# A change to a kernel

A Trainium2 kernel in raw Bass. Each change is traced through the code before it is run; then its result is given, and at the end why.

## The inputs

From the reference program:

~~~python
kernel_name = 'mk_perceiver_d1_seqx_r4_f44c73'
~~~

The reference program's inputs, by name, type and shape:

~~~text
x: float32 [16, 64, 512]
ctx_512: float32 [16, 1601, 128]
L0_xattn_Wq: float32 [512, 512]
L0_xattn_Wkv_expand: float32 [1024, 128]
L0_xattn_Wout: float32 [512, 512]
L0_attn_q_a_w: float32 [192, 512]
L0_attn_q_a_ln_w: float32 [192]
L0_attn_q_b_w: float32 [5120, 192]
L0_attn_kv_a_w: float32 [192, 512]
L0_attn_kv_a_ln_w: float32 [128]
L0_attn_kv_b_w: float32 [5120, 128]
L0_attn_o_w: float32 [512, 1280]
L0_ffn_gate_w: float32 [64, 512]
L0_ffn_gate_up_proj: float32 [64, 512, 384]
L0_ffn_down_proj: float32 [64, 192, 512]
L0_ffn_shared_gate_w: float32 [384, 512]
L0_ffn_shared_up_w: float32 [384, 512]
L0_ffn_shared_down_w: float32 [512, 384]
~~~

## The kernel

This version passes the check below. Parts that the changes do not touch are left out, as marked.

~~~python
from contextlib import ExitStack
import numpy as np
import concourse.bass as bass
from concourse import mybir
B, SQ, D = 16, 64, 512
TOK = B * SQ
P = 128
NT = TOK // P
KD = D // P
XH, XD, XL = 16, 32, 128
MH, DN, DR, DV = 20, 192, 64, 64
QR, KL = 192, 128
E, TOPK, CAP, FI = 64, 6, 128, 192
SI = 2 * FI
H3 = FI // 3
R = 4
ROWS = TOK + CAP
NEG = -1.0e30
FLOOR = -3.0e38
C_ID, C_MASK, C_BEFORE, C_IOTA, C_ONES = 0, 128, 256, 384, 512
C_COS, C_SIN, C_TOK = 640, 704, 768
C_SPARE, C_EPS5, C_EPS6, C_HEAD, C_COLS = 776, 777, 778, 779, 784
def constant_table():
# ... lines 24 to 35 left out
    cos, sin = np.cos(emb), np.sin(emb) * sign
    c[:, C_COS:C_COS + DR] = np.tile(cos, (2, 1))
    c[:, C_SIN:C_SIN + DR] = np.tile(sin, (2, 1))
    c[:, C_TOK:C_TOK + NT] = P * np.arange(NT)[None, :] + p[:, None] + 1
    c[:, C_SPARE] = TOK + 1 + p
    c[:, C_HEAD:C_HEAD + 4] = p[:, None] // XD == np.arange(4)[None, :]
    c[:, C_EPS5] = 1e-5
    c[:, C_EPS6] = 1e-6
    return c
def attend(units, before):
    o = []
    for u in range(len(units) + 3):
        o.extend(before.get(u, []))
        for lag, kind in enumerate("SRTA"):
            if 0 <= u - lag < len(units):
                o.append((kind,) + units[u - lag])
    return o
def second_and_next(t, cross=True, start=True):
    def job(*names, at=t):
        return [("job", n, at) for n in names]
    def norm(n, at):
        return [("stat", n, at)], [("norm", n, at)]
    b = [(("B", k), t) for k in range(MH // 4)]
    a = [(("A", k), t + 1) for k in range(XH // 4)]
    if cross:
        units = [a[0], a[1], b[0], b[1], a[2], b[2], a[3], b[3], b[4]]
        before = {1: job("aT"), 2: job("v2_0", "r0", "l0"), 3: job("v2_1", "l1"), 4: job("v2_2"),
                  5: job("r1", "l2"), 6: [], 7: job("l3"), 8: job("r2", "l4")}
        if start:
            before[0] = [("ctx", "ctx", t + 2)]
            before[3] = norm("ln1", t + 2)[0] + before[3]
            before[4] = norm("ln1", t + 2)[1] + before[4]
    else:
        units = b
        before = {0: job("aT", "v2_0", "r0", "l0"), 1: job("v2_1", "l1"), 2: job("v2_2", "r1", "l2"),
                  3: job("l3"), 4: job("r2", "l4")}
    o = attend(units, before)
    o = o[:-3]
    last = [("T",) + b[4], ("A",) + b[3], ("A",) + b[4]]
    if start:
        o += job("k", "v", "xT", at=t + 2)
    if cross:
        stat, end = norm("ln2", t + 1)
        o += job("o", at=t + 1) + stat + last[:2] + end + last[2:] + job("x2T", at=t + 1)
    else:
        o += last
    stat, end = norm("ln3", t)
    o += job("o2") + stat
    if cross:
        o += job("a", at=t + 1)
    o += end
    if start:
        o += job("q", at=t + 2)
    return o + job("x3T")
def first_steps():
    def job(*names, at=0):
        return [("job", n, at) for n in names]
    o = [("stat", "ln1", 0), ("norm", "ln1", 0), ("ctx", "ctx", 0)] + job("k", "v", "xT", "q")
    o += attend([(("A", k), 0) for k in range(XH // 4)],
                {1: [("stat", "ln1", 1), ("norm", "ln1", 1), ("ctx", "ctx", 1)], 3: job("M0"), 4: job("M1"), 5: job("M2"), 6: job("M3", "M4")})
    o += job("M5", "M6", "M7") + job("k", "v", "xT", at=1) + job("o") + [("stat", "ln2", 0), ("norm", "ln2", 0)] + job("x2T", "M8")
    return o + job("a") + job("q", at=1) + job("M9")
REPEATS = 3
FIRST = first_steps()
LOOP = second_and_next(0) + second_and_next(1)
LAST = second_and_next(6, start=False) + second_and_next(7, cross=False, start=False)
ALL = FIRST + [(k, n, t + 2 * i) for i in range(REPEATS) for k, n, t in LOOP] + LAST
NTH = {kind: {(n, t): c for c, (n, t) in enumerate((n, t) for k, n, t in ALL if k == kind)} for kind in ("job", "S")}
PER_LOOP = {kind: sum(k == kind for k, _, _ in LOOP) for kind in ("job", "S")}
NJOBS, NUNITS = len(NTH["job"]), len(NTH["S"])
assert PER_LOOP["job"] % 2 == 0 and PER_LOOP["S"] % 6 == 0
def nth(kind, name, i, t):
    if type(i) is int:
        return NTH[kind][name, t + 2 * i]
    n = [NTH[kind][name, t + 2 * k] - k * PER_LOOP[kind] for k in range(REPEATS)]
    assert min(n) == max(n), (name, t, n)
    return n[0]
def build(nc, x, ctxT, consts, wqT, wkvT, woutT, waT, lnq, lnkv, wqb, wqrT, wkb, wvbT, woT,
          gateT, gate_up, down, sgT, suT, sdT, out):
    fp32, u32 = mybir.dt.float32, mybir.dt.uint32
    ALU, ACT, AX = mybir.AluOpType, mybir.ActivationFunctionType, mybir.AxisListType
    hold = ExitStack()
    with hold:
        x3n_rows = nc.dram_tensor("x3n_rows", [ROWS, D], fp32).ap()
        sums = nc.dram_tensor("sums", [ROWS, D], fp32).ap()
        def sb(name, shape, dt=fp32):
            return hold.enter_context(nc.sbuf_tensor(name, shape, dt))
# ... lines 123 to 125 left out
        small = sb("small", [P, 64])
        ARENA = 43700
        arena = sb("arena", [P, ARENA])
        used = [0]
        def take(*shape):
            n = int(np.prod(shape))
            v = arena[:, used[0]:used[0] + n]
            used[0] += n
            assert used[0] <= ARENA, used
            if len(shape) == 2:
                v = v.rearrange("p (a b) -> p a b", b=shape[1])
            elif len(shape) == 3:
                v = v.rearrange("p (a b c) -> p a b c", b=shape[1], c=shape[2])
            return v
# ... lines 140 to 143 left out
        xn2, x2T = take(D), take(KD, P)
        dead_at_last_tile = used[0]
        M0, M1 = take(MH, KL), take(MH, KL)
# ... lines 147 to 150 left out
        krz = take(2, P)
# ... lines 152 to 173 left out
        chosen_by, before, rank_of = take(NT, E), take(NT, E), take(NT * TOPK)
# ... lines 175 to 180 left out
        LN = ("ln1", "ln2", "ln3")
        stat = small[:, 0:6]
# ... lines 183 to 191 left out
        def bank_pair(name):
            return [hold.enter_context(nc.psum_tensor(f"{name}{k}", [P, 512], fp32)) for k in range(2)]
        job_bank, s_bank, t_bank, a_bank = (bank_pair(n) for n in ("job_bank", "s_bank", "t_bank", "a_bank"))
        PER = {}
        def sem(name, per=0):
            s = hold.enter_context(nc.semaphore(name))
            PER[name] = per
            return s, name
        def at(s, i, k):
            return i * PER[s[1]] + k
        def tiles(i, t):
            return i * 2 + (t + 1)
        def units(name, i, t, behind=0):
            n = nth("S", name, i, t) + 1 - behind
            return n if type(i) is int else i * PER_LOOP["S"] + n
        def wait_unit(eng, s, name, i, t, behind=0):
            if nth("S", name, i, t) + 1 > behind:
                eng.wait_ge(s[0], units(name, i, t, behind))
        loaded = {n: sem(f"loaded_{n}") for n in (
            "consts", "ctx", "x0", "x1", "wkv", "wq", "qkb0", "qkb1", "wout", "wa", "qr0", "qr1",
# ... lines 212 to 214 left out
        ctx_ready = sem("ctx_ready")
        ln_var, ln_std, ln_done = ({n: sem(f"{what}_{n}") for n in LN} for what in ("ln_var", "ln_std", "ln_done"))
        rms_sum, rms_std = sem("rms_sum"), sem("rms_std")
        zeros_ready = sem("zeros_ready")
        kz_ready = sem("kz_ready")
        scores_ready, masked_ready = sem("scores_ready"), sem("masked_ready")
# ... lines 221 to 226 left out
        zero_ready, spare_stored = sem("zero_ready"), sem("spare_stored")
        def bank_of(i, name, t):
            return job_bank[nth("job", name, i, t) % 2]
        def jobs(i, n):
            return n // 2 + 1 if type(i) is int else i * (PER_LOOP["job"] // 2) + (n // 2 + 1)
        def wait_filled(eng, i, name, t):
            n = nth("job", name, i, t)
            eng.wait_ge(filled[n % 2][0], jobs(i, n))
        def wait_copied(eng, i, *names, free_for=None):
            latest = {}
            if free_for is not None:
                n = nth("job", free_for[0], i, free_for[1]) - 2
                latest[n % 2] = n
            for name, t in names:
                n = nth("job", name, i, t)
                latest[n % 2] = max(n, latest.get(n % 2, n))
            for slot, n in sorted(latest.items()):
                if n >= 0:
                    eng.wait_ge(copied[slot][0], jobs(i, n))
        JOBS_IN = [(NJOBS + 1) // 2, NJOBS // 2]
        def residual(i, t):
            return x_all[:, t] if type(i) is int else x_all[:, bass.ds(i * 2 + t, 1), :].rearrange("p o d -> p (o d)")
        def tokens(i, t):
            return slice(t * P, (t + 1) * P) if type(i) is int else bass.ds(i * (2 * P) + t * P, P)
        def all_steps(eng, do):
            for kind, name, t in FIRST:
                do(0, kind, name, t)
            with eng.Fori(0, REPEATS) as i:
                for kind, name, t in LOOP:
                    do(i, kind, name, t)
            for kind, name, t in LAST:
                do(0, kind, name, t)
# ... lines 259 to 280 left out
        def _(sp):
            sp.sem_inc(rows_gone[0], 1)
            xt = x.rearrange("(t p) d -> p t d", p=P)
            sp.dma_start(cst[:], consts).then_inc(loaded["consts"][0], 16)
            sp.dma_start(x_all[:, 0:2], xt[:, 0:2]).then_inc(loaded["x0"][0], 16)
            sp.dma_start(ctxT_all, ctxT).then_inc(loaded["ctx"][0], 16)
            sp.dma_start(WkvT, wkvT).then_inc(loaded["wkv"][0], 16)
            sp.dma_start(WqT, wqT.rearrange("(k p) n -> p k n", p=P)).then_inc(loaded["wq"][0], 16)
            for c in range(2):
                h = slice(c * MH // 2, (c + 1) * MH // 2)
                for dst, src in ((wqb0[:, h], wqb[0:P, h]), (wkb0[:, h], wkb[0:P, h]),
                                 (wqb1[0:DN - P, h], wqb[P:DN, h]), (wkb1[0:DN - P, h], wkb[P:DN, h])):
                    sp.dma_start(dst, src).then_inc(loaded[f"qkb{c}"][0], 16)
            for name, dst, src in (
                    ("wout", WoutT, woutT.rearrange("(k p) n -> p k n", p=P)),
                    ("wa", WaT, waT.rearrange("(k p) n -> p k n", p=P)),
                    ("lnq0", lnq0, lnq[0:P]), ("lnq1", lnq1[0:QR - P], lnq[P:QR]), ("lnkv", lnk, lnkv),
                    ("wvb", WvbT, wvbT), ("qr0", WqrT0, wqrT[0:P]), ("qr1", WqrT1[0:QR - P], wqrT[P:QR]),
                    ("x1", x_all[:, 2:NT], xt[:, 2:NT])):
                sp.dma_start(dst, src).then_inc(loaded[name][0], 16)
            wait_filled(sp, 0, "M9", 0)
            sp.dma_start(WoT, woT.rearrange("(k p) n -> p k n", p=P)).then_inc(loaded["wo"][0], 16)
            def step(i, kind, name, t):
                if (kind, name) == ("norm", "ln3"):
                    sp.wait_ge(ln_done["ln3"][0], tiles(i, t))
                    rows = x3n_rows[tokens(i, t), :]
                    sp.dma_start(rows, xn3).then_inc(rows_stored[0], 16)
                    sp.wait_ge(rows_stored[0], 16 * (t + 1) if type(i) is int else i * 32 + 16 * (t + 1))
                    sp.sem_inc(rows_gone[0], 1)
                if (kind, name, t) == ("job", "x3T", NT - 2) and type(i) is int:
                    wait_copied(sp, 0, ("a", NT - 1), ("x3T", NT - 2))
                    sp.dma_start(WgT, gateT.rearrange("(k p) n -> p k n", p=P)).then_inc(loaded["gate"][0], 16)
                    sp.dma_start(WsgT, sgT.rearrange("(k p) n -> p k n", p=P)).then_inc(loaded["sg"][0], 16)
                    sp.dma_start(WsuT, suT.rearrange("(k p) n -> p k n", p=P)).then_inc(loaded["su"][0], 16)
                    sp.dma_start(WsdT, sdT.rearrange("(k p) n -> p k n", p=P)).then_inc(loaded["sd"][0], 16)
            all_steps(sp, step)
            for k in range(2):
                sp.wait_ge(copied[k][0], JOBS_IN[k])
            def load_expert(i, r):
                e = i * R + r
                sp.dma_start(wgu[:, r], gate_up[bass.ds(e, 1)].rearrange("o (k p) n -> p (o k) n", p=P)).then_inc(w_loaded[r][0], 16)
                rows = down[bass.ds(e, 1)].rearrange("o (f m) n -> m (o f) n", m=3)
                for m in range(3):
                    dst = wd1[0:H3, r] if m == 2 else wd0[m * H3:(m + 1) * H3, r]
                    sp.dma_start(dst, rows[m]).then_inc(w_loaded[r][0], 16)
            for r in range(R):
                load_expert(0, r)
            for h in range(2):
                sp.wait_ge(down_added[0], (h + 1) * NT // 2)
                sp.dma_start(sums[h * TOK // 2:(h + 1) * TOK // 2].rearrange("(t p) d -> p t d", p=P),
                             x_all[:, h * NT // 2:(h + 1) * NT // 2]).then_inc(sums_stored[0], 16)
            with sp.Fori(1, E // R) as i:
                for r in range(R):
                    sp.wait_ge(eo_filled[0], i * R + (r + 1 - R))
                    load_expert(i, r)
            sp.wait_ge(added[0], 16 * E)
            sp.dma_start(out, sums[0:TOK]).then_inc(out_stored[0], 16)
            sp.wait_ge(out_stored[0], 16)
        @block.gpsimd
        def _(pool):
            def stand():
                nc.gpsimd.tensor_tensor(small[:, 61:62], eps5, eps5, ALU.add)
            pool.memset(x3nT[:, 0, 0:D], 0.0).then_inc(zero_ready[0], 1)
            pool.wait_ge(zero_ready[0], 1)
            pool.dma_start(x3n_rows[TOK:ROWS], x3nT[:, 0, 0:D]).then_inc(spare_stored[0], 16)
            pool.dma_start(sums[TOK:ROWS], x3nT[:, 0, 0:D]).then_inc(spare_stored[0], 16)
            pool.wait_ge(spare_stored[0], 32)
            pool.wait_ge(loaded["consts"][0], 16)
            pool.wait_ge(loaded["ctx"][0], 16)
            nc.gpsimd.memset(krz, 0.0).then_inc(zeros_ready[0], 1)
            pool.wait_ge(zeros_ready[0], 1)
            def step(i, kind, name, t):
                if kind == "ctx":
                    if t + (type(i) is not int) > 0:
                        wait_filled(pool, i, "v", t - 1)
                        if type(i) is not int:
                            stand()
                    nc.gpsimd.tensor_copy(ctx_cur, ctxT_all[:, tokens(i, t)]).then_inc(ctx_ready[0], 1)
                elif kind == "S" and name[0] == "A":
                    hg = name[1]
                    if hg == 0:
                        wait_copied(pool, i, ("k", t))
                    if hg == 0:
                        wait_unit(pool, scores_ready, name, i, t, behind=1)
                    elif hg >= 2:
                        wait_unit(pool, scores_ready, ("A", hg - 2), i, t)
                    nc.gpsimd.tensor_tensor(
                        kz[:, hg % 2], kT[:, hg].unsqueeze(1).to_broadcast([P, 4, P]),
                        cst[:, C_HEAD:C_HEAD + 4].unsqueeze(2).to_broadcast([P, 4, P]), ALU.mult).then_inc(kz_ready[0], 1)
                elif kind == "R":
                    n = nth("S", name, i, t)
                    wait_unit(pool, rden_ready, name, i, t)
                    nc.gpsimd.tensor_tensor(
                        probs[:, n % 3], probs[:, n % 3], rden[:, n % 3, :].unsqueeze(2).to_broadcast([P, 4, P]),
                        ALU.mult).then_inc(norm_done[0], 1)
            all_steps(pool, step)
            pool.wait_ge(choice_ready[0], 1)
            for t in range(NT):
                nc.gpsimd.tensor_scalar(
                    pair[:, t * TOPK:(t + 1) * TOPK, 0], choice[:, t * TOPK:(t + 1) * TOPK],
                    cst[:, C_TOK + t:C_TOK + t + 1], None, ALU.mult)
# ... lines 382 to 385 left out
            def rows_in_place(dst, e, n):
                nc.gpsimd.tensor_copy(dst, row_of[:, bass.ds(e, 1)]).then_inc(rows_copied[0], 1)
                pool.wait_ge(rows_copied[0], n + 1)
                stand()
            def gather(i, r, n):
                pool.wait_ge(gx_turned[0], i * R + (r + 1 - R))
                rows_in_place(gather_rows[:, r:r + 1], i * R + r, n)
                nc.gpsimd.indirect_dma_start(
                    gx[:, r], None, x3n_rows, bass.IndirectOffsetOnAxis(gather_rows[:, r:r + 1], 0)
                ).then_inc(gx_loaded[r][0], 16)
            def add(i, r, n):
                pool.wait_ge(eo_ready[0], at(eo_ready, i, r + 1))
                rows_in_place(add_rows[:, r:r + 1], i * R + r, n)
                nc.gpsimd.indirect_dma_start(
                    sums, bass.IndirectOffsetOnAxis(add_rows[:, r:r + 1], 0), eo[:, r], None,
                    compute_op=ALU.add).then_inc(added[0], 16)
            pool.wait_ge(rows_known[0], 1)
            pool.wait_ge(rows_stored[0], 16 * NT)
            for r in range(R):
                nc.gpsimd.indirect_dma_start(
                    gx[:, r], None, x3n_rows, bass.IndirectOffsetOnAxis(row_of[:, r:r + 1], 0)
                ).then_inc(gx_loaded[r][0], 16)
            pool.wait_ge(sums_stored[0], 32)
            with pool.Fori(0, E // R - 1) as i:
                for r in range(R):
                    add(i, r, i * 2 * R + 2 * r)
                    gather(i + 1, r, i * 2 * R + 2 * r + 1)
                    pool.wait_ge(added[0], at(added, i, 16 * (r + 1)))
            for r in range(R):
                add(E // R - 1, r, (E // R - 1) * 2 * R + r)
                pool.wait_ge(added[0], at(added, E // R - 1, 16 * (r + 1)))
        @block.scalar
        def _(act):
            act.wait_ge(loaded["consts"][0], 16)
            def step(i, kind, name, t):
                def to(dst, src=None):
                    wait_filled(act, i, name, t)
                    n = nth("job", name, i, t)
                    return nc.scalar.copy(dst, job_bank[n % 2][:, :] if src is None else src).then_inc(copied[n % 2][0], 1)
                def flat(v):
                    return v.rearrange("p a b -> p (a b)")
                if kind == "stat":
                    act.wait_ge(ln_var[name][0], tiles(i, t))
                    nc.scalar.activation(std[name], mv[name][:, 1:2], ACT.Sqrt, bias=eps5).then_inc(ln_std[name][0], 1)
                elif kind == "S":
                    n, scale = nth("S", name, i, t), (float(DN + DR) if name[0] == "B" else float(XD)) ** -0.5
                    wait_unit(act, masked_ready, name, i, t)
                    wait_unit(act, pT_ready, name, i, t, behind=3)
                    for j in range(4):
                        last = nc.scalar.activation(
                            probs[:, n % 3, j], masked[:, n % 2, j], ACT.Exp, bias=nmx[:, n % 3, j:j + 1],
                            scale=scale, accum_out=den[:, n % 3, j:j + 1])
                    last.then_inc(exp_done[0], 1)
                elif kind == "A":
                    n, hg = nth("S", name, i, t), name[1]
                    wait_unit(act, av_ready, name, i, t)
                    if name[0] == "B":
                        last = nc.scalar.copy(c2T[:, 2 * hg:2 * hg + 2], a_bank[n % 2][:, 0:2 * P].rearrange("p (a b) -> p a b", b=P))
                    else:
                        last = nc.scalar.copy(cT[:, hg], a_bank[n % 2][:, 0:P])
                    last.then_inc(av_copied[0], 1)
                elif kind == "job":
                    if name[0] == "M":
                        n, m = nth("job", name, i, t), int(name[1])
                        bank = job_bank[n % 2][:, :].rearrange("p (a b c) -> p a b c", a=2, c=P)
                        wait_filled(act, i, name, t)
                        nc.scalar.copy(M0[:, 2 * m:2 * m + 2], bank[:, 0])
                        nc.scalar.copy(M1[0:QR - P, 2 * m:2 * m + 2], bank[0:QR - P, 1]).then_inc(copied[n % 2][0], 1)
                    elif name == "k":
                        to(flat(kT))
                    elif name == "x2T":
                        to(flat(x2T))
                    elif name == "a":
                        bank = bank_of(i, name, t)
                        wait_filled(act, i, name, t)
                        nc.scalar.activation(junk[:, 0:QR], bank[:, 0:QR], ACT.Square, accum_out=ss[:, 0:1])
                        nc.scalar.activation(junk[:, QR:QR + KL], bank[:, QR:QR + KL], ACT.Square, accum_out=ss[:, 1:2]).then_inc(rms_sum[0], 1)
                        act.wait_ge(rms_sum[0], tiles(i, t))
                        nc.scalar.activation(rms[:, 0:1], ss[:, 0:1], ACT.Sqrt, bias=eps6, scale=1.0 / QR)
                        nc.scalar.activation(rms[:, 1:2], ss[:, 1:2], ACT.Sqrt, bias=eps6, scale=1.0 / KL).then_inc(rms_std[0], 1)
                    elif name in ("v2_0", "v2_1"):
                        m = int(name[3])
                        to(v2[:, m * 512:(m + 1) * 512])
                    elif name == "v2_2":
                        to(v2[:, 1024:MH * DV], bank_of(i, name, t)[:, 0:MH * DV - 1024])
                    elif name[0] == "r":
                        m = int(name[1])
                        w = min(4, MH // 2 - 4 * m)
                        to(flat(qr[:, 4 * m:4 * m + w]), bank_of(i, name, t)[:, 0:w * P])
                    elif name[0] == "l" and int(name[1]) % 2 == 0:
                        m = int(name[1])
                        to(flat(ql[:, 4 * m:4 * m + 4]))
                    elif name == "x3T":
                        to(x3nT[:, :, tokens(i, t)], bank_of(i, name, t)[:, :].rearrange("p (k t) -> p k t", t=P))
            all_steps(act, step)
            for n in range(2):
                act.wait_ge(gate_filled[0], n + 1)
                nc.scalar.copy(lgT[0:E, n * 512:(n + 1) * 512], job_bank[n][0:E, :]).then_inc(gate_copied[0], 1)
            for n in range(2 * (SI // P)):
                act.wait_ge(up_filled[0], n + 1)
                if n >= 2:
                    act.wait_ge(up_done[0], n - 1)
                nc.scalar.activation(silu_s[:, n % 2], [s_bank, t_bank][n % 2][0][:, :], ACT.Silu).then_inc(up_silu[0], 1)
                if n == 0:
                    act.wait_ge(lg_shifted[0], 1)
                    nc.scalar.activation(ex, lg, ACT.Exp).then_inc(lg_exp[0], 1)
            act.wait_ge(table_filled[0], 1)
            nc.scalar.copy(silu_e[:, 0, 0:P], a_bank[1][:, 0:P]).then_inc(table_copied[0], 1)
            def expert(i, r):
                act.wait_ge(gx_turned[0], at(gx_turned, i, r + 1))
                act.wait_ge(gu_filled[0], i * R + max(r - 1, 0) if type(i) is int and i == 0 else i * R + (r - 1))
                nc.scalar.copy(gxT[:, r % 2], t_bank[r % 2][:, :]).then_inc(gxT_copied[0], 1)
                act.wait_ge(gu_filled[0], at(gu_filled, i, r + 1))
                act.wait_ge(hid_ready[0], i * R + max(r - 1, 0) if type(i) is int and i == 0 else i * R + (r - 1))
                nc.scalar.activation(silu_e[0:H3, r % 2], s_bank[r % 2][0:H3, 0:3 * P], ACT.Silu).then_inc(silu_done[0], 1)
            act.wait_ge(table_turned[0], 1)
            for r in range(R):
                expert(0, r)
            with act.Fori(1, E // R) as i:
                for r in range(R):
                    expert(i, r)
        @block.vector
        def _(dve):
            for n in ("consts", "x0"):
                dve.wait_ge(loaded[n][0], 16)
            dve.wait_ge(zeros_ready[0], 1)
            def links_of(kind, name):
                return 2 if (kind, name) == ("job", "a") else int(kind in ("stat", "norm", "S"))
            links = [0]
            LINKS_PER_LOOP = sum(links_of(k, n) for k, n, _ in LOOP)
            FIRST_LINKS = sum(links_of(k, n) for k, n, _ in FIRST)
            scale_of = {"A": float(XD) ** -0.5, "B": float(DN + DR) ** -0.5}
            def step(i, kind, name, t):
                in_loop = type(i) is not int
                def chained(ins):
                    links[0] += 1
                    ins.then_inc(dve_chain[0], 1)
                    dve.wait_ge(dve_chain[0], i * LINKS_PER_LOOP + links[0] if in_loop else links[0])
                def stand():
                    if in_loop:
                        nc.vector.memset(small[:, 60:61], 0.0)
                def to(dst, src=None):
                    wait_filled(dve, i, name, t)
                    n = nth("job", name, i, t)
                    nc.vector.tensor_copy(dst, job_bank[n % 2][:, :] if src is None else src).then_inc(copied[n % 2][0], 1)
                def flat(v):
                    return v.rearrange("p a b -> p (a b)")
                if kind == "stat":
                    if name != "ln1":
                        wait_copied(dve, i, ("o" if name == "ln2" else "o2", t))
                    stand()
                    chained(nc.vector.bn_stats(stat, residual(i, t)))
                    stand()
                    nc.vector.bn_aggr(mv[name], stat).then_inc(ln_var[name][0], 1)
                elif kind == "norm":
                    dve.wait_ge(ln_std[name][0], tiles(i, t))
                    chained(nc.vector.reciprocal(rstd[name], std[name]))
                    if name == "ln3":
                        dve.wait_ge(rows_gone[0], tiles(i, t))
                    dst = {"ln1": xn1, "ln2": xn2, "ln3": xn3}[name]
                    nc.vector.tensor_scalar(dst, residual(i, t), mv[name][:, 0:1], rstd[name],
                                            ALU.subtract, ALU.mult).then_inc(ln_done[name][0], 1)
                elif kind == "S":
                    n = nth("S", name, i, t)
                    wait_unit(dve, scores_ready, name, i, t)
                    stand()
                    for j in range(4):
# ... lines 553 to 561 left out
                elif kind == "T":
                    n = nth("S", name, i, t)
                    wait_unit(dve, pT_ready, name, i, t)
                    wait_unit(dve, av_ready, name, i, t, behind=2)
                    nc.vector.tensor_copy(flat(probsT[:, n % 2]), t_bank[n % 2][:, :]).then_inc(pT_copied[0], 1)
                elif kind == "job":
# ... lines 568 to 580 left out
                    elif name == "a":
                        kr = bank[:, QR + KL:QR + KL + DR]
                        cos, sin, h = cst[:, C_COS:C_COS + DR], cst[:, C_SIN:C_SIN + DR], DR // 2
                        dve.wait_ge(rms_sum[0], tiles(i, t))
                        nc.vector.tensor_tensor(rot1, kr, cos, ALU.mult)
                        nc.vector.tensor_tensor(rot2[:, 0:h], kr[:, h:DR], sin[:, 0:h], ALU.mult)
                        chained(nc.vector.tensor_tensor(rot2[:, h:DR], kr[:, 0:h], sin[:, h:DR], ALU.mult))
                        for c in range(2):
                            nc.vector.tensor_tensor(an[:, QR + KL + c * DR:QR + KL + (c + 1) * DR], rot1, rot2, ALU.add)
                        dve.wait_ge(rms_std[0], tiles(i, t))
                        chained(nc.vector.reciprocal(rrms, rms))
                        nc.vector.tensor_scalar(an[:, 0:QR], bank[:, 0:QR], rrms[:, 0:1], None, ALU.mult)
                        nc.vector.tensor_scalar(an[:, QR:QR + KL], bank[:, QR:QR + KL], rrms[:, 1:2], None, ALU.mult).then_inc(copied[slot][0], 1)
                    elif name == "aT":
                        wait_filled(dve, i, name, t)
                        nc.vector.tensor_scalar(qc0, bank[:, 0:P], lnq0, None, ALU.mult)
                        nc.vector.tensor_scalar(qc1[0:QR - P], bank[0:QR - P, P:2 * P], lnq1[0:QR - P], None, ALU.mult)
                        nc.vector.tensor_scalar(klT, bank[:, 2 * P:3 * P], lnk, None, ALU.mult)
                        nc.vector.tensor_copy(krz[0:DR, 0], bank[0:DR, 3 * P:4 * P])
                        nc.vector.tensor_copy(krz[DR:2 * DR, 1], bank[DR:2 * DR, 3 * P:4 * P]).then_inc(copied[slot][0], 1)
            for kind, name, t in FIRST:
                step(0, kind, name, t)
            assert links[0] == FIRST_LINKS
            for n in ("lnq0", "lnq1", "lnkv", "x1"):
                dve.wait_ge(loaded[n][0], 16)
            with dve.Fori(0, REPEATS) as i:
                for kind, name, t in LOOP:
                    step(i, kind, name, t)
            links[0] = FIRST_LINKS + REPEATS * LINKS_PER_LOOP
            for kind, name, t in LAST:
                step(0, kind, name, t)
            count = [0]
            def link(ins):
                count[0] += 1
                ins.then_inc(route_chain[0], 1)
                dve.wait_ge(route_chain[0], count[0])
            def bc8(v8):
                return v8.unsqueeze(2).to_broadcast([P, NT, E])
            def shared_product(n):
                m, half = n % (SI // P), n // (SI // P)
                dve.wait_ge(up_silu[0], n + 1)
                nc.vector.tensor_tensor(hidT[:, m, half * 512:(half + 1) * 512], silu_s[:, n % 2],
                                        [s_bank, t_bank][n % 2][1][:, :], ALU.mult).then_inc(up_done[0], 1)
# ... lines 624 to 676 left out
            def expert(i, r):
                dve.wait_ge(silu_done[0], at(silu_done, i, r + 1))
                dve.wait_ge(eo_filled[0], i * R + max(r - 1, 0) if type(i) is int and i == 0 else i * R + (r - 1))
                g = silu_e[0:H3, r % 2].rearrange("p (m t) -> p m t", t=P)
                u = s_bank[r % 2][H3:2 * H3, 0:3 * P].rearrange("p (m t) -> p m t", t=P)
                nc.vector.tensor_tensor(hid_e[0:H3, r % 2].rearrange("p (m t) -> p m t", t=P), g[:, 0:3:2], u[:, 0:3:2], ALU.mult)
                nc.vector.tensor_tensor(hid_e[H3:2 * H3, r % 2, 0:P], g[:, 1], u[:, 1], ALU.mult).then_inc(hid_ready[0], 1)
            def output(i, r):
                dve.wait_ge(eo_filled[0], at(eo_filled, i, r + 1))
                if not (type(i) is int and i == 0):
                    dve.wait_ge(added[0], 16 * (i * R + (r + 1 - R)))
                e = i * R + r
                w = idx_w[:, 1, bass.ds(e, 1)] if type(i) is not int else idx_w[:, 1, e:e + 1]
                nc.vector.tensor_scalar(eo[:, r], job_bank[r % 2][:, :], w, None, ALU.mult).then_inc(eo_ready[0], 1)
# ... lines 691 to 700 left out
        def _(pe):
            mm = nc.tensor.matmul
            met = set()
            def loads(*names):
                for n in names:
                    if n not in met:
                        met.add(n)
                        pe.wait_ge(loaded[n][0], 16 * (4 if n[:3] == "qkb" else 1))
            def job(i, name, t):
                n = nth("job", name, i, t)
                bank, slot = job_bank[n % 2], n % 2
                def ready(*names):
                    wait_copied(pe, i, *((m, t) for m in names), free_for=(name, t))
                if name[0] == "M":
                    m = int(name[1])
                    loads("qkb0", *(("qkb1",) if 2 * m + 1 >= MH // 2 else ()))
                    ready()
                    for a, (r0, rn) in enumerate(((0, P), (P, QR - P))):
                        for b in range(2):
                            h = 2 * m + b
                            o = bank[0:rn, (2 * a + b) * P:(2 * a + b + 1) * P]
                            mm(o, wqb0[:, h, r0:r0 + rn], wkb0[:, h], start=True, stop=False)
                            last = mm(o, wqb1[0:DN - P, h, r0:r0 + rn], wkb1[0:DN - P, h], start=False, stop=True)
                elif name == "k":
                    loads("wkv", "ctx")
                    ready()
                    pe.wait_ge(ctx_ready[0], tiles(i, t))
                    for m in range(KD):
                        last = mm(bank[:, m * P:(m + 1) * P], WkvT[:, m * P:(m + 1) * P], ctx_cur, start=True, stop=True)
                elif name == "v":
                    ready()
                    last = mm(bank[:, :], ctx_cur, WkvT[:, D:2 * D], start=True, stop=True)
                elif name in ("xT", "x2T", "x3T"):
                    ln, src = {"xT": ("ln1", xn1), "x2T": ("ln2", xn2), "x3T": ("ln3", xn3)}[name]
                    ready()
                    pe.wait_ge(ln_done[ln][0], tiles(i, t))
                    for k in range(KD):
                        last = nc.tensor.transpose(bank[:, k * P:(k + 1) * P], src[:, k * P:(k + 1) * P], ident)
                elif name == "q":
                    loads("wq")
                    ready("xT")
                    for m in range(KD):
                        for k in range(KD):
# ... lines 744 to 768 left out
                        mm(o, WqrT0[:, m * P:(m + 1) * P], qc0, start=True, stop=False)
                        last = mm(o, WqrT1[0:QR - P, m * P:(m + 1) * P], qc1[0:QR - P], start=False, stop=True)
                elif name[0] == "l":
                    ready("aT")
                    for j in range(4):
                        h, o = 4 * int(name[1]) + j, bank[:, j * P:(j + 1) * P]
                        mm(o, M0[:, h], qc0, start=True, stop=False)
                        last = mm(o, M1[0:QR - P, h], qc1[0:QR - P], start=False, stop=True)
                elif name == "o2":
                    ready()
                    wait_unit(pe, av_copied, ("B", MH // 4 - 1), i, t)
                    for k in range(MH // 2):
                        last = mm(bank[:, :], c2T[:, k], WoT[:, k], start=k == 0, stop=k == MH // 2 - 1)
                last.then_inc(filled[slot][0], 1)
            def step(i, kind, name, t):
                if kind == "job":
                    job(i, name, t)
                elif kind == "S":
                    n, (which, hg) = nth("S", name, i, t), name
                    wait_unit(pe, masked_ready, name, i, t, behind=2)
                    if which == "B":
                        wait_copied(pe, i, (f"l{hg}", t), (f"r{hg // 2}", t))
                        for j in range(4):
                            o, h = s_bank[n % 2][:, j * P:(j + 1) * P], 4 * hg + j
                            mm(o, ql[:, h], klT, start=True, stop=False)
                            last = mm(o, qr[:, h // 2], krz[:, h % 2], start=False, stop=True)
                    else:
                        if hg == 0:
                            wait_copied(pe, i, ("q", t))
                        pe.wait_ge(kz_ready[0], t * 4 + hg + 1 if type(i) is int else i * 8 + (t * 4 + hg + 1))
                        last = mm(s_bank[n % 2][:, :], qT[:, hg], kz[:, hg % 2].rearrange("p a b -> p (a b)"), start=True, stop=True)
                    last.then_inc(scores_ready[0], 1)
                elif kind == "T":
                    n = nth("S", name, i, t)
                    wait_unit(pe, norm_done, name, i, t)
                    wait_unit(pe, pT_copied, name, i, t, behind=2)
                    for j in range(4):
                        last = nc.tensor.transpose(t_bank[n % 2][:, j * P:(j + 1) * P], probs[:, n % 3, j], ident)
                    last.then_inc(pT_ready[0], 1)
                elif kind == "A":
                    n, (which, hg) = nth("S", name, i, t), name
                    wait_unit(pe, pT_copied, name, i, t)
                    wait_unit(pe, av_copied, name, i, t, behind=2)
                    if name == ("A", 0):
                        wait_copied(pe, i, ("v", t))
                    elif name == ("B", 0):
                        wait_copied(pe, i, *((f"v2_{c}", t) for c in range(3)))
                    for j in range(4):
                        h = 4 * hg + j
                        if which == "B":
                            o = a_bank[n % 2][DV * (j % 2):DV * (j % 2) + DV, j // 2 * P:j // 2 * P + P]
                            last = mm(o, v2[:, h * DV:(h + 1) * DV], probsT[:, n % 2, j], start=True, stop=True)
                        else:
                            last = mm(a_bank[n % 2][XD * j:XD * (j + 1), 0:P], v[:, h * XD:(h + 1) * XD],
                                      probsT[:, n % 2, j], start=True, stop=True)
                    last.then_inc(av_ready[0], 1)
            pe.wait_ge(loaded["consts"][0], 16)
            for kind, name, t in FIRST:
                step(0, kind, name, t)
            for n in ("wvb", "qr0", "qr1", "wo"):
                pe.wait_ge(loaded[n][0], 16)
            with pe.Fori(0, REPEATS) as i:
                for kind, name, t in LOOP:
                    step(i, kind, name, t)
            for kind, name, t in LAST:
                step(0, kind, name, t)
            for k in range(2):
                pe.wait_ge(copied[k][0], JOBS_IN[k])
            pe.wait_ge(loaded["gate"][0], 16)
            for n in range(2):
                for k in range(KD):
# ... lines 840 to 845 left out
            last.then_inc(logits_ready[0], 1)
            pe.wait_ge(loaded["sg"][0], 16)
            pe.wait_ge(loaded["su"][0], 16)
            for n in range(2 * (SI // P)):
                m, half = n % (SI // P), n // (SI // P)
# ... lines 851 to 858 left out
            mm(a_bank[0][:, :], cst[:, C_BEFORE:C_BEFORE + P], chosen_by.rearrange("p t e -> p (t e)"), start=True, stop=False)
            mm(a_bank[0][:, :], cst[:, C_ONES:C_ONES + P], before.rearrange("p t e -> p (t e)"), start=False, stop=True).then_inc(pos_filled[0], 1)
            pe.wait_ge(loaded["sd"][0], 16)
            pe.wait_ge(up_done[0], 2 * (SI // P))
            for t in range(NT):
# ... lines 864 to 876 left out
            def before_down(i, r):
                first = type(i) is int and i == 0
                pe.wait_ge(gx_loaded[r][0], at(gx_loaded[r], i, 16))
                if not first or r >= 2:
                    pe.wait_ge(gxT_copied[0], i * R + (r - 1))
                for k in range(KD):
                    last = nc.tensor.transpose(t_bank[r % 2][:, k * P:(k + 1) * P], gx[:, r, k * P:(k + 1) * P], ident)
                last.then_inc(gx_turned[0], 1)
                pe.wait_ge(w_loaded[r][0], at(w_loaded[r], i, 64))
                pe.wait_ge(gxT_copied[0], at(gxT_copied, i, r + 1))
                if not first or r >= 2:
                    pe.wait_ge(hid_ready[0], i * R + (r - 1))
# ... lines 889 to 894 left out
            def down_product(i, r):
                first = type(i) is int and i == 0
                pe.wait_ge(hid_ready[0], at(hid_ready, i, r + 1))
                if not first or r >= 2:
                    pe.wait_ge(eo_ready[0], i * R + (r - 1))
                mm(job_bank[r % 2][:, :], hid_e[:, r % 2, 0:P], wd0[:, r], start=True, stop=False)
                mm(job_bank[r % 2][:, :], hid_e[0:H3, r % 2, P:2 * P], wd1[0:H3, r], start=False, stop=True).then_inc(eo_filled[0], 1)
# ... lines 902 to 911 left out
def kernel(x, ctx_512, L0_xattn_Wq, L0_xattn_Wkv_expand, L0_xattn_Wout, L0_attn_q_a_w, L0_attn_q_a_ln_w,
# ... lines 913 to 934 left out
    aps = [nc.dram_tensor(k, v.shape, mybir.dt.from_np(v.dtype), kind="ExternalInput").ap() for k, v in arrays.items()]
    out = nc.dram_tensor("out", (TOK, D), mybir.dt.float32, kind="ExternalOutput").ap()
# ... lines 937 to 940 left out
~~~

## The check

Each version is built for the chip and then run in the instruction-level simulator with its race detector on. The run must end, and the outputs must be finite and agree with the reference within bounds. A version can fail by a data race, a semaphore race, a deadlock, NaN or inf, wrong values, a read of memory that it has not written, or a refusal by the build. The simulator fills memory that was never written with NaN and refuses most reads of bytes that still belong to an earlier tile. The race detector takes semaphore waits and drains, with what follows from them, as order. Queue order serves between TensorE's matmuls and transposes, except in the row-tile case below; on another engine it does not order a compute instruction's write after an earlier compute instruction's read, whatever the distance. It also counts as data races, when nothing orders them, two engines on one PSUM bank and 32-partition quadrant, reads included; two matmuls from different row tiles of one tiling mode into one bank and quadrant; and two Pool instructions in which different Q7 cores both read or both write the same 16 partitions, the cores being counted from each operand's start partition. A wait on an engine's compute instruction covers its earlier compute instructions. Most reads of SBUF or PSUM bytes last written under another tensor's name are refused, padding included.

## Change 1, to the kernel above

~~~diff
--- before.py
+++ after.py
@@ -42,59 +42,68 @@
     c[:, C_EPS5] = 1e-5
     c[:, C_EPS6] = 1e-6
     return c
-def attend(units, before):
+def attend(units, between):
     o = []
     for u in range(len(units) + 3):
-        o.extend(before.get(u, []))
-        for lag, kind in enumerate("SRTA"):
+        if u < len(units):
+            o.append(("S",) + units[u])
+        o.extend(between.get(u, []))
+        for lag, kind in ((1, "R"), (2, "T"), (3, "A")):
             if 0 <= u - lag < len(units):
                 o.append((kind,) + units[u - lag])
     return o
+def job(t, *names):
+    return [("job", n, t) for n in names]
+def keys(t, *groups):
+    return [("K", ("A", g), t) for g in groups]
 def second_and_next(t, cross=True, start=True):
-    def job(*names, at=t):
-        return [("job", n, at) for n in names]
-    def norm(n, at):
-        return [("stat", n, at)], [("norm", n, at)]
     b = [(("B", k), t) for k in range(MH // 4)]
     a = [(("A", k), t + 1) for k in range(XH // 4)]
     if cross:
         units = [a[0], a[1], b[0], b[1], a[2], b[2], a[3], b[3], b[4]]
-        before = {1: job("aT"), 2: job("v2_0", "r0", "l0"), 3: job("v2_1", "l1"), 4: job("v2_2"),
-                  5: job("r1", "l2"), 6: [], 7: job("l3"), 8: job("r2", "l4")}
+        between = {1: job(t, "r0", "l0") + keys(t + 1, 2), 2: job(t, "l1"), 3: job(t, "v2_0", "r1") + keys(t + 1, 3),
+                   4: job(t, "l2"), 5: job(t, "l3"), 6: job(t, "v2_1"), 7: job(t, "r2", "l4"), 8: job(t, "v2_2")}
         if start:
-            before[0] = [("ctx", "ctx", t + 2)]
-            before[3] = norm("ln1", t + 2)[0] + before[3]
-            before[4] = norm("ln1", t + 2)[1] + before[4]
+            between[4] = between[4] + [("stat", "ln1", t + 2)]
+            between[5] = [("norm", "ln1", t + 2)] + between[5]
     else:
         units = b
-        before = {0: job("aT", "v2_0", "r0", "l0"), 1: job("v2_1", "l1"), 2: job("v2_2", "r1", "l2"),
-                  3: job("l3"), 4: job("r2", "l4")}
-    o = attend(units, before)
-    o = o[:-3]
-    last = [("T",) + b[4], ("A",) + b[3], ("A",) + b[4]]
+        between = {0: job(t, "l1"), 1: job(t, "v2_0", "r1", "l2"), 2: job(t, "l3", "v2_1"), 3: job(t, "r2", "l4"), 4: job(t, "v2_2")}
+    o = job(t, "aT") + (job(t, "r0", "l0") if not cross else [])
     if start:
-        o += job("k", "v", "xT", at=t + 2)
+        o.append(("ctx", "ctx", t + 2))
+    o += attend(units, between)
+    del o[o.index(("R",) + b[4]) + 1:]
+    if start:
+        o += job(t + 2, "xT")
+    o += [("T",) + b[3], ("A",) + (a[3] if cross else b[2])]
+    if start:
+        o += job(t + 2, "v")
+    o += [("T",) + b[4]]
     if cross:
-        stat, end = norm("ln2", t + 1)
-        o += job("o", at=t + 1) + stat + last[:2] + end + last[2:] + job("x2T", at=t + 1)
-    else:
-        o += last
-    stat, end = norm("ln3", t)
-    o += job("o2") + stat
+        o += job(t + 1, "o") + [("stat", "ln2", t + 1)]
+    o += [("A",) + b[3], ("A",) + b[4]]
     if cross:
-        o += job("a", at=t + 1)
-    o += end
+        o.append(("norm", "ln2", t + 1))
+    o += job(t, "o2") + [("stat", "ln3", t)]
+    if cross:
+        o += job(t + 1, "x2T")
     if start:
-        o += job("q", at=t + 2)
-    return o + job("x3T")
+        o += job(t + 2, "k") + keys(t + 2, 0, 1)
+    if cross:
+        o += job(t + 1, "a")
+    o.append(("norm", "ln3", t))
+    if start:
+        o += job(t + 2, "q")
+    return o + job(t, "x3T")
 def first_steps():
-    def job(*names, at=0):
-        return [("job", n, at) for n in names]
-    o = [("stat", "ln1", 0), ("norm", "ln1", 0), ("ctx", "ctx", 0)] + job("k", "v", "xT", "q")
+    o = [("stat", "ln1", 0), ("norm", "ln1", 0), ("ctx", "ctx", 0)] + job(0, "v", "k") + keys(0, 0, 1) + job(0, "xT", "q")
+    o += [("stat", "ln1", 1), ("norm", "ln1", 1)]
     o += attend([(("A", k), 0) for k in range(XH // 4)],
-                {1: [("stat", "ln1", 1), ("norm", "ln1", 1), ("ctx", "ctx", 1)], 3: job("M0"), 4: job("M1"), 5: job("M2"), 6: job("M3", "M4")})
-    o += job("M5", "M6", "M7") + job("k", "v", "xT", at=1) + job("o") + [("stat", "ln2", 0), ("norm", "ln2", 0)] + job("x2T", "M8")
-    return o + job("a") + job("q", at=1) + job("M9")
+                {1: keys(0, 2), 2: [("ctx", "ctx", 1)] + keys(0, 3) + job(0, "M0"), 3: job(0, "M1"), 4: job(0, "M2"), 5: job(0, "M3")})
+    o += job(0, "M4", "M5", "M6", "M7")
+    o += job(1, "xT", "v") + job(0, "o") + [("stat", "ln2", 0), ("norm", "ln2", 0)] + job(0, "M8", "x2T")
+    return o + job(1, "k") + keys(1, 0, 1) + job(0, "a") + job(1, "q") + job(0, "M9")
 REPEATS = 3
 FIRST = first_steps()
 LOOP = second_and_next(0) + second_and_next(1)
@@ -341,29 +350,27 @@
             def stand():
                 nc.gpsimd.tensor_tensor(small[:, 61:62], eps5, eps5, ALU.add)
             pool.memset(x3nT[:, 0, 0:D], 0.0).then_inc(zero_ready[0], 1)
+            nc.gpsimd.memset(krz, 0.0).then_inc(zeros_ready[0], 1)
             pool.wait_ge(zero_ready[0], 1)
             pool.dma_start(x3n_rows[TOK:ROWS], x3nT[:, 0, 0:D]).then_inc(spare_stored[0], 16)
             pool.dma_start(sums[TOK:ROWS], x3nT[:, 0, 0:D]).then_inc(spare_stored[0], 16)
-            pool.wait_ge(spare_stored[0], 32)
             pool.wait_ge(loaded["consts"][0], 16)
             pool.wait_ge(loaded["ctx"][0], 16)
-            nc.gpsimd.memset(krz, 0.0).then_inc(zeros_ready[0], 1)
-            pool.wait_ge(zeros_ready[0], 1)
             def step(i, kind, name, t):
                 if kind == "ctx":
                     if t + (type(i) is not int) > 0:
-                        wait_filled(pool, i, "v", t - 1)
+                        wait_filled(pool, i, "k", t - 1)
                         if type(i) is not int:
                             stand()
                     nc.gpsimd.tensor_copy(ctx_cur, ctxT_all[:, tokens(i, t)]).then_inc(ctx_ready[0], 1)
-                elif kind == "S" and name[0] == "A":
+                elif kind == "K":
                     hg = name[1]
                     if hg == 0:
                         wait_copied(pool, i, ("k", t))
-                    if hg == 0:
-                        wait_unit(pool, scores_ready, name, i, t, behind=1)
-                    elif hg >= 2:
+                    if hg >= 2:
                         wait_unit(pool, scores_ready, ("A", hg - 2), i, t)
+                    elif type(i) is not int or t > 0:
+                        wait_unit(pool, scores_ready, ("A", hg + 2), i, t - 1)
                     nc.gpsimd.tensor_tensor(
                         kz[:, hg % 2], kT[:, hg].unsqueeze(1).to_broadcast([P, 4, P]),
                         cst[:, C_HEAD:C_HEAD + 4].unsqueeze(2).to_broadcast([P, 4, P]), ALU.mult).then_inc(kz_ready[0], 1)
@@ -400,6 +407,7 @@
                     sums, bass.IndirectOffsetOnAxis(add_rows[:, r:r + 1], 0), eo[:, r], None,
                     compute_op=ALU.add).then_inc(added[0], 16)
             pool.wait_ge(rows_known[0], 1)
+            pool.wait_ge(spare_stored[0], 32)
             pool.wait_ge(rows_stored[0], 16 * NT)
             for r in range(R):
                 nc.gpsimd.indirect_dma_start(
@@ -417,6 +425,7 @@
         @block.scalar
         def _(act):
             act.wait_ge(loaded["consts"][0], 16)
+            act.wait_ge(spare_stored[0], 32)
             def step(i, kind, name, t):
                 def to(dst, src=None):
                     wait_filled(act, i, name, t)
@@ -508,7 +517,6 @@
         def _(dve):
             for n in ("consts", "x0"):
                 dve.wait_ge(loaded[n][0], 16)
-            dve.wait_ge(zeros_ready[0], 1)
             def links_of(kind, name):
                 return 2 if (kind, name) == ("job", "a") else int(kind in ("stat", "norm", "S"))
             links = [0]
@@ -523,7 +531,8 @@
                     dve.wait_ge(dve_chain[0], i * LINKS_PER_LOOP + links[0] if in_loop else links[0])
                 def stand():
                     if in_loop:
-                        nc.vector.memset(small[:, 60:61], 0.0)
+                        k = 59 if kind == "S" else 60
+                        nc.vector.memset(small[:, k:k + 1], 0.0)
                 def to(dst, src=None):
                     wait_filled(dve, i, name, t)
                     n = nth("job", name, i, t)
@@ -603,6 +612,7 @@
             assert links[0] == FIRST_LINKS
             for n in ("lnq0", "lnq1", "lnkv", "x1"):
                 dve.wait_ge(loaded[n][0], 16)
+            dve.wait_ge(zeros_ready[0], 1)
             with dve.Fori(0, REPEATS) as i:
                 for kind, name, t in LOOP:
                     step(i, kind, name, t)
@@ -722,13 +732,13 @@
                             mm(o, wqb0[:, h, r0:r0 + rn], wkb0[:, h], start=True, stop=False)
                             last = mm(o, wqb1[0:DN - P, h, r0:r0 + rn], wkb1[0:DN - P, h], start=False, stop=True)
                 elif name == "k":
-                    loads("wkv", "ctx")
                     ready()
-                    pe.wait_ge(ctx_ready[0], tiles(i, t))
                     for m in range(KD):
                         last = mm(bank[:, m * P:(m + 1) * P], WkvT[:, m * P:(m + 1) * P], ctx_cur, start=True, stop=True)
                 elif name == "v":
+                    loads("wkv")
                     ready()
+                    pe.wait_ge(ctx_ready[0], tiles(i, t))
                     last = mm(bank[:, :], ctx_cur, WkvT[:, D:2 * D], start=True, stop=True)
                 elif name in ("xT", "x2T", "x3T"):
                     ln, src = {"xT": ("ln1", xn1), "x2T": ("ln2", xn2), "x3T": ("ln3", xn3)}[name]
@@ -775,6 +785,7 @@
                         mm(o, M0[:, h], qc0, start=True, stop=False)
                         last = mm(o, M1[0:QR - P, h], qc1[0:QR - P], start=False, stop=True)
                 elif name == "o2":
+                    pe.wait_ge(loaded["wo"][0], 16)
                     ready()
                     wait_unit(pe, av_copied, ("B", MH // 4 - 1), i, t)
                     for k in range(MH // 2):
@@ -811,8 +822,8 @@
                     wait_unit(pe, av_copied, name, i, t, behind=2)
                     if name == ("A", 0):
                         wait_copied(pe, i, ("v", t))
-                    elif name == ("B", 0):
-                        wait_copied(pe, i, *((f"v2_{c}", t) for c in range(3)))
+                    elif which == "B" and hg % 2 == 0:
+                        wait_copied(pe, i, (f"v2_{hg // 2}", t))
                     for j in range(4):
                         h = 4 * hg + j
                         if which == "B":
@@ -825,7 +836,7 @@
             pe.wait_ge(loaded["consts"][0], 16)
             for kind, name, t in FIRST:
                 step(0, kind, name, t)
-            for n in ("wvb", "qr0", "qr1", "wo"):
+            for n in ("wvb", "qr0", "qr1"):
                 pe.wait_ge(loaded[n][0], 16)
             with pe.Fori(0, REPEATS) as i:
                 for kind, name, t in LOOP:
~~~

### Trace

1. Hunks in order.
 - Step lists: `attend` puts S before `between` and R/T/A after it. `K` becomes its own kind. `aT`, `ctx`, `xT`, `v`, `k`, `v2_*`, `r*`, `l*` and the norms move. This touches job_bank parity and every count taken from `NTH`.
 - Pool: the `krz` memset is earlier, two waits leave, ctx waits for `k` instead of `v`, and `K` has new waits for `kz`.
 - `spare_stored` is now awaited before the gathers and at ACT's start.
 - DVE: the `zeros_ready` wait moves to before the loop, and `stand` uses column 59 for S.
 - PE: the wkv and ctx waits move from `k` to `v`, the `wo` wait moves into `o2`, and `v2` waits are made per part.

2. Does the list surgery keep every unit? With `cross`, the nine units put R b4 at u=9. After it `attend` would give T b3, A a3, T b4, A b3, A b4. The `del` removes exactly these, and the code re-adds T b3, `a[3]`, T b4, A b3, A b4. Without `cross`, R b4 is at u=5 and the A after T b3 is b2, as written. The list is complete.

3. Do the register counts still agree (`assert min(n) == max(n)`)? FIRST holds v,k,xT,q,M0..M7,xT,v,o,M8,x2T,k,a,q,M9 = 21 jobs. Each loop half has 12 + 9 = 21, so PER_LOOP is 42, which is even; S is 18, a multiple of 6. Distance from the end for carried names, FIRST against the loop half: v 7 and 7, o 6 and 6, x2T 4 and 4, k 3 and 3, a 2 and 2, q 1 and 1. M8 and M9 stand where o2 and x3T stand. `nth("job","k",i,1)` is 17 for all three trips. `("A",2)` at tiles 1 and 2 lies in the same trip as its user. The counts agree.

4. Is `kz_ready` numbered in schedule order? K runs (0,0),(0,1),(0,2),(0,3),(1,0),(1,1); then each half gives (t+1,2),(t+1,3),(t+2,0),(t+2,1). The PE wait `t * 4 + hg + 1`, plus 8i in the loop, matches. The last trip ends with K(7,0) and K(7,1), and LAST supplies 7,2 and 7,3, reaching 32. Closed.

5. Can `kz` be overwritten while PE reads it? K(t,0) waits for scores of `("A", hg + 2), i, t - 1`, the previous user of slot 0. K(t,1) waits for A3 of t-1, and hg 2 and 3 wait for A0 and A1. Tile 0 has no earlier reader. For `kT`, ACT's copy of k(t+2) waits for filled k, issued by PE after S(A,3) of t+1, which waited for all four K of that tile. Pool reads are therefore finished.

6. Could K deadlock? Piece t: S a0 and S a1 use K0 and K1 made earlier. K2 comes after S a1 and needs only scores a0. S a2 is at u=4. K3 at u=3 needs scores a1, and S a3 is at u=6. In FIRST, K2 comes at u=1 before S a2 at u=2, and K3 at u=2 before S a3. At a piece's end K(t+2,0) needs `copied` k, whose ACT copy needs only PE's k. No cycle.

7. `ctx_cur`: both `v` and `k` read it, and `v` is now first with the wait `ctx_ready`, `tiles(i, t)`. Pool rewrites after filled k(t-1), the later reader, so v is covered too. The first trip's ctx 2 waits for job 17. The ctx load is awaited by Pool, which feeds `ctx_cur`. `loads("wkv")` sits in the first v, before the first k.

8. B units in PE order. Cross: r0,l0 at u=1 before S b0; l1 at 2 before b1 at 3; r1 at 3 and l2 at 4 before b2 at 5; l3 at 5 before b3 at 7; r2,l4 at 7 before b4 at 8. Without cross: r0,l0 up front, l1 at 0, r1,l2 at 1, l3 at 2, r2,l4 at 3. Every needed job is issued earlier, and its copy on ACT or DVE stands behind units whose scores are already issued, so `wait_copied` resolves.

9. `v2` waits: `v2_0` holds heads 0-7 (hg 0,1), `v2_1` 8-15 (hg 2,3), `v2_2` 16-19 (hg 4). `hg % 2 == 0` with `hg // 2` asks for the right part each time. A b0 is at u=5 with v2_0 at 3; A b2 at u=8 with v2_1 at 6; A b4 follows v2_2 at 8. The non-cross case has A b0 at 3 with v2_0 at 1. Overwrites for the next tile follow a filled job that PE issues after this tile's A units.

10. `v` moves to just after A a3, the last reader of the old `v`. Its copy waits for filled v, and matmuls complete in program order, so the reads are done. `xn1` in FIRST: norm ln1,1 now follows job q. ACT's branches handle neither xT nor q, so their copies fall in DVE's partly omitted `step`; `q` must be filled after xT has read `xn1`. In the loop, norm ln1 comes after DVE's `aT` wait, again after the old xT.

11. DVE scratch: `stat` and `mv` are rewritten after an earlier read on one queue, where queue order does not help. Between two stats always stands a norm with `chained(nc.vector.reciprocal(...))`, and the next bn_stats is itself chained before bn_aggr writes `mv`. `rstd` is likewise covered by the chained bn_stats. Good.

12. `stand`: column 59 is written only for S, with S's chain link between one and the next; column 60 is separated by the chain links of the stat and of the norm that follows it. Whether another view of `small` holds column 59 is in left-out lines 183 to 191; nothing printed shows an overlap.

13. `x3nT` is read by two Pool DMAs and rewritten by ACT's x3T. ACT now has `act.wait_ge(spare_stored[0], 32)`, which needs both full increments. The spare rows in `x3n_rows` and `sums` are awaited before the first gather. `sums[0:TOK]` is disjoint from them.

14. `krz`: first DVE writer is `aT`, in the loop, after the moved `zeros_ready` wait. PE's reads follow `copied` aT, so the zero halves are ordered through DVE. In FIRST nobody uses it. Both Pool memsets start at partition 0, so the core shares agree.

15. `wo`: loaded after filled M9, read only by `o2`, which now waits for 16; no PE step needed by M9 comes after that wait. M9's copy is awaited by r0 (job 22, free_for 20), before l0 reads `M0`.

16. The tail: `o` waits for the last A-unit copy, which ACT does before stat ln2; o2 needs av_copied of b4, after ACT's stat ln2, which needs only `o`. x2T needs norm ln2, issued on DVE before o2. `a` needs x2T copied; norm ln3 follows on DVE. SP's gate loads still wait for a(7) and x3T(6), after every cross job. No cycle.

17. Weighing: no printed line leaves an access open. The riskiest new access is Pool's early write of `kz` for the next tile, closed by `wait_unit(pool, scores_ready, ("A", hg + 2), i, t - 1)`. The residual doubt is column 59 and the omitted DVE lines. The forecast is that the version passes.

Verdict before the run: it passes the check (chance of passing: 83 in 100).

### Result

The version passed the check.

## Why change 1 passed

A near version read memory that it had not written, or went out of bounds:

~~~text
RuntimeError: Attempt to read data for sbuf tensor arena (id: 10) accessed memory that's uninitialized
~~~

From that version to this one:

~~~diff
--- before.py
+++ after.py
@@ -77,7 +77,5 @@
     if start:
         o += job(t + 2, "xT")
-    o += [("T",) + b[3]]
-    if cross:
-        o += [("A",) + a[3]]
+    o += [("T",) + b[3], ("A",) + (a[3] if cross else b[2])]
     if start:
         o += job(t + 2, "v")
@@ -534,5 +532,6 @@
                 def stand():
                     if in_loop:
-                        nc.vector.memset(small[:, 60:61], 0.0)
+                        k = 59 if kind == "S" else 60
+                        nc.vector.memset(small[:, k:k + 1], 0.0)
                 def to(dst, src=None):
                     wait_filled(dve, i, name, t)
@@ -734,11 +733,11 @@
                             last = mm(o, wqb1[0:DN - P, h, r0:r0 + rn], wkb1[0:DN - P, h], start=False, stop=True)
                 elif name == "k":
-                    loads("wkv", "ctx")
                     ready()
-                    pe.wait_ge(ctx_ready[0], tiles(i, t))
                     for m in range(KD):
                         last = mm(bank[:, m * P:(m + 1) * P], WkvT[:, m * P:(m + 1) * P], ctx_cur, start=True, stop=True)
                 elif name == "v":
+                    loads("wkv")
                     ready()
+                    pe.wait_ge(ctx_ready[0], tiles(i, t))
                     last = mm(bank[:, :], ctx_cur, WkvT[:, D:2 * D], start=True, stop=True)
                 elif name in ("xT", "x2T", "x3T"):
~~~

The order `job(0, "v", "k")` makes `v` the first reader of `ctx_cur`; before the change it was `k`. TensorE issues in program order, so a wait inside `k` cannot hold back the `v` matmul ahead of it. The order is kept by `loads("wkv")` and `pe.wait_ge(ctx_ready[0], tiles(i, t))`, which now stand in `v`. For tile 0 the count is 1, which Pool's `tensor_copy` into `ctx_cur` raises after waiting for the `ctx` load. `k` follows on the same engine and is covered by those waits.

The near version left both waits in `k`. Its first `v` therefore read `ctx_cur` and `WkvT[:, D:2 * D]` with no wait for either writer. The message names only `arena`, and which of the two operands it met is not printed; `ctx_cur` or `WkvT` is likely. The rule that a read of unwritten bytes is refused comes from the check and the message. That engines run unsynchronized except through semaphores is what the Trainium skill's architecture overview states, so a chip would likely multiply stale bytes there (not run).

The other end is closed as well. Pool rewrites `ctx_cur` only after `wait_filled(pool, i, "k", t - 1)`, and `k` is now the later of the two readers.

The trace in hindsight. The forecast was right. Step 7 decided it: it saw that `v` comes first, that it carries `ctx_ready` and `loads("wkv")`, and that Pool's rewrite waits for `k`, job 17 for tile 2. The counts recompute: 21 jobs in FIRST, 21 per loop half, PER_LOOP 42, kz_ready reaching 32. Step 17 ranked the `kz` write as riskiest, while the near version broke at the access of step 7. Steps 10, 12 and 16 rested partly on left-out lines: the DVE copies, the `small` views and the body of `o`. The pass settles column 59 and those copies for the simulator's checks only.

To carry over. When a step list is reordered so that another job becomes the first reader of a shared buffer on an in-order engine, check that the waits for the buffer's writers move to that job, and that the wait guarding the rewrite names the new last reader.
